# A change to a kernel

A Trainium2 kernel in raw Bass for eight cores. Each change is traced through the code before it is run; then its result is given, and at the end why.

## The inputs

From the reference program:

~~~python
kernel_name = 'mk_hybrid_d1_jaxref_r8_d144c7'
~~~

The reference program's inputs, by name, type and shape, before any split over the cores:

~~~text
L0_attn_a_x: float32 [4, 1024, 128]
L0_attn_a_ln1_w: float32 [128]
L0_attn_a_ln1_b: float32 [128]
L0_attn_a_ln2_w: float32 [128]
L0_attn_a_ln2_b: float32 [128]
L0_attn_a_time_decay: float32 [128]
L0_attn_a_time_first: float32 [128]
L0_attn_a_tmk: float32 [128]
L0_attn_a_tmv: float32 [128]
L0_attn_a_tmr: float32 [128]
L0_attn_a_att_kw: float32 [128, 128]
L0_attn_a_att_vw: float32 [128, 128]
L0_attn_a_att_rw: float32 [128, 128]
L0_attn_a_att_ow: float32 [128, 128]
L0_attn_a_f_tmk: float32 [128]
L0_attn_a_f_tmr: float32 [128]
L0_attn_a_f_kw: float32 [512, 128]
L0_attn_a_f_rw: float32 [128, 128]
L0_attn_a_f_vw: float32 [128, 512]
L0_attn_b_Wq: float32 [128, 128]
L0_attn_b_bq: float32 [128]
L0_attn_b_Wk: float32 [128, 128]
L0_attn_b_bk: float32 [128]
L0_attn_b_Wv: float32 [128, 128]
L0_attn_b_bv: float32 [128]
L0_attn_b_Wo: float32 [128, 128]
L0_attn_b_bo: float32 [128]
L0_attn_b_gamma: float32 [128]
L0_attn_b_beta: float32 [128]
L0_attn_b_rel_bias: float32 [16, 32, 32]
L0_ffn_gate: float32 [128, 8]
L0_ffn_W1: float32 [8, 128, 256]
L0_ffn_b1: float32 [8, 256]
L0_ffn_W2: float32 [8, 256, 128]
L0_ffn_b2: float32 [8, 128]
~~~

## The kernel

This version passes the check below. Parts that the changes do not touch are left out, as marked.

~~~python
from contextlib import ExitStack
import numpy as np
import concourse.bass as bass
from concourse import mybir
F32 = mybir.dt.float32
BF16 = mybir.dt.bfloat16
F32R = mybir.dt.float32r
ALU = mybir.AluOpType
ACT = mybir.ActivationFunctionType
AX = mybir.AxisListType
P = 128
CORES = 8
# ... lines 13 to 18 left out
CH = 512
NB = T // P
FB = 4
E, HB = 8, 2
# ... lines 23 to 42 left out
HALVES = 2
HQ, HS = NOWN // HALVES, SLOTS // HALVES
# ... lines 45 to 70 left out
(LN1W, LN1B, LN2W, LN2B, DECAY, FIRST, TMK, TMV, TMR, FTMK, FTMR, GAM, BET, BO, BQ, BK,
 BV, C_EPS, C_EPS2, C_ONE) = range(20)
def build(nc, x, w, out):
    with ExitStack() as ctx:
# ... lines 75 to 93 left out
        XP = sb("XP", [P, T])
# ... lines 95 to 121 left out
        negw, mix1, bqs = small[:, 0:1], small[:, 1:6], small[:, 6:7]
# ... lines 123 to 152 left out
        def vec(i):
            return at_col["vecs"][:, i:i + 1]
# ... lines 155 to 166 left out
        class Norm:
# ... lines 168 to 190 left out
            def pe_centre(self, e, c):
# ... lines 192 to 197 left out
                if self.own_first:
                    ps, blocks = (t.rearrange("p (a two n) -> p a two n", two=2, n=P) for t in (self.cent_ps(c), self.src(c)))
                    for side in range(2):
                        for k, part in enumerate(("centre_even", "centre_odd")):
                            m = e.matmul(ps[:, :, side, :], at_col[part], blocks[:, :, (side + k) % 2, :], start=(k == 0),
# ... lines 203 to 216 left out
            def act_scale(self, e, c):
# ... lines 218 to 222 left out
                if self.twice:
                    ins = e.activation(logs[:, 0, :], self.var_ps(c), ACT.Ln, scale=1.0 + EPS, bias=vec(C_EPS2))
                else:
                    ins = e.activation(logs[:, 0, :], self.var_ps(c), ACT.Ln, bias=vec(C_EPS))
                if self.keep:
                    ins = e.activation(logs[:, 1, :], self.var_ps(c), ACT.Ln, bias=vec(C_EPS))
# ... lines 229 to 231 left out
            def dve(self, e, c):
# ... lines 233 to 239 left out
                ins = e.tensor_tensor(dst, self.cent_ps(c), factors[:, 0, :], ALU.mult)
                if self.keep:
                    ins = e.tensor_tensor(self.keep(c), self.cent_ps(c), factors[:, 1, :], ALU.mult)
                ins.then_inc(self.normed, 1)
            def act_affine(self, e, c):
                e.wait_ge(self.normed, self.base + c + 1)
                e.activation(self.dst(c), self.bufs[c % self.nb][3], ACT.Identity, scale=vec(self.affine[0]),
                             bias=vec(self.affine[1])).then_inc(self.affined, 1)
# ... lines 248 to 263 left out
        class TimeMix:
# ... lines 265 to 290 left out
            def dve_prepare(self, e):
# ... lines 292 to 295 left out
                e.tensor_scalar(mix1, at_col["vecs"][:, TMK:FTMR + 1], -1.0, 1.0, ALU.mult, ALU.add)\
# ... lines 297 to 300 left out
                for m in range(3):
                    e.tensor_scalar(self.WM[:, m, 0, :], kvr[:, m, :], vec(TMK + m), None, ALU.mult)
                    last = e.tensor_scalar(self.WM[:, m, 1, :], kvr[:, m, :], mix1[:, m:m + 1], None, ALU.mult)
                last.then_inc(self.weights, 1)
            def act_prepare(self, e):
                e.activation(small[:, 7:8], vec(DECAY), ACT.Exp).then_inc(self.decay, 1)
                e.wait_ge(self.decay, 1)
                e.activation(negw, small[:, 7:8], ACT.Copy, scale=-1.0).then_inc(self.decay, 1)
            def pe_kvr(self, e, c):
# ... lines 310 to 319 left out
                for m, ps in enumerate((self.k(c), self.v(c), self.r_ps)):
                    for half, src in enumerate((self.hi(H, c), self.lo(H, c))):
                        last = e.matmul(ps, self.WM[:, m, half, :], src, start=(half == 0), stop=(half == 1),
# ... lines 323 to 333 left out
            def dve_exponents(self, e, c):
                ea, u = self.EA[c % 2], vec(FIRST)
# ... lines 336 to 340 left out
                e.tensor_tensor_scan(self.hi(self.PPC, c), negw.to_broadcast([P, TC]), self.k(c),
                                     self.PPC[:, c * TC:c * TC + 1], ALU.add, ALU.max).then_inc(self.max, 1)
# ... lines 343 to 345 left out
                e.scalar_tensor_tensor(out=self.PM[c % 2], in0=self.k(c), scalar=u, in1=self.lo(self.PPC, c),
                                       op0=ALU.add, op1=ALU.max).then_inc(self.pm, 1)
                e.scalar_tensor_tensor(out=ea[:, 0, :], in0=self.lo(self.PPC, c), scalar=negw,
                                       in1=self.hi(self.PPC, c), op0=ALU.add, op1=ALU.subtract)
                e.tensor_tensor(ea[:, 1, :], self.k(c), self.hi(self.PPC, c), ALU.subtract)
                e.wait_ge(self.pm, c + 1)
                e.scalar_tensor_tensor(out=ea[:, 3, :], in0=self.k(c), scalar=u, in1=self.PM[c % 2],
                                       op0=ALU.add, op1=ALU.subtract).then_inc(self.expo, 1)
            def pool_exponent(self, e, c):
                e.wait_ge(self.pm, c + 1)
                e.tensor_tensor(self.EA[c % 2][:, 2, :], self.lo(self.PPC, c), self.PM[c % 2],
                                ALU.subtract).then_inc(self.expo_pool, 1)
# ... lines 358 to 361 left out
            def dve_scans(self, e, c):
                ex = self.EA[c % 2]
                e.wait_ge(self.exped, c + 1)
                e.tensor_tensor(self.EV[c % 2], ex[:, 1, :], self.v(c), ALU.mult).then_inc(self.ev, 1)
                if c:
                    e.wait_ge(self.bb, c)
                e.tensor_tensor_scan(self.hi(self.BBC, c), ex[:, 0, :], ex[:, 1, :], self.BBC[:, c * TC:c * TC + 1],
                                     ALU.mult, ALU.add).then_inc(self.bb, 1)
# ... lines 370 to 372 left out
                e.tensor_tensor_scan(self.hi(self.AAC, c), ex[:, 0, :], self.EV[c % 2], self.AAC[:, c * TC:c * TC + 1],
                                     ALU.mult, ALU.add).then_inc(self.aa, 1)
                e.tensor_tensor(self.NV[c % 2], ex[:, 3, :], self.v(c), ALU.mult).then_inc(self.nv, 1)
            def pool_sums(self, e, c):
# ... lines 377 to 380 left out
                e.tensor_tensor(self.G3[c % 2], ex[:, 2, :], self.lo(self.BBC, c), ALU.mult).then_inc(self.den0, 1)
                e.wait_ge(self.den0, c + 1)
                e.tensor_tensor(self.G3[c % 2], self.G3[c % 2], ex[:, 3, :], ALU.add).then_inc(self.den, 1)
                e.wait_ge(self.aa, c + 1)
                e.tensor_tensor(self.G1[c % 2], ex[:, 2, :], self.lo(self.AAC, c), ALU.mult).then_inc(self.g, 1)
            def dve_den(self, e, c):
                e.wait_ge(self.sig, c + 1)
                e.wait_ge(self.den, c + 1)
                e.scalar_tensor_tensor(out=self.G3[c % 2], in0=self.SG[c % 2][:, 0, :], scalar=1.0, in1=self.G3[c % 2],
                                       op0=ALU.add, op1=ALU.mult).then_inc(self.num, 1)
                e.wait_ge(self.g, c + 1)
                e.wait_ge(self.nv, c + 1)
                e.tensor_tensor(self.NV[c % 2], self.NV[c % 2], self.G1[c % 2], ALU.add).then_inc(self.num, 1)
                e.wait_ge(self.num, 2 * c + 2)
                e.tensor_tensor(self.NV[c % 2], self.NV[c % 2], self.SG[c % 2][:, 1, :], ALU.mult).then_inc(self.numa, 1)
# ... lines 396 to 402 left out
            def dve_rw(self, e, c):
                e.wait_ge(self.inv, c + 1)
                e.wait_ge(self.numa, c + 1)
                e.tensor_tensor(self.G1[c % 2], self.NV[c % 2], self.RC[c % 2], ALU.mult).then_inc(self.rw, 1)
# ... lines 407 to 413 left out
            def dve_add(self, e, c):
                e.wait_ge(self.out, c + 1)
                e.tensor_tensor(tile(XP, c), self.o_ps, tile(XP, c), ALU.add).then_inc(self.added, 1)
        class ChannelMix:
# ... lines 418 to 430 left out
            def dve_prepare(self, e, _):
                e.wait_ge(s_c["cm"], 16)
                e.tensor_scalar(self.WR[:, 0, :], at_col["f_rw"], vec(FTMR), None, ALU.mult)
                e.tensor_scalar(self.WR[:, 1, :], at_col["f_rw"], mix1[:, 4:5], None, ALU.mult).then_inc(self.weights, 1)
            def dve_mix(self, e, c):
# ... lines 436 to 438 left out
                e.tensor_scalar(self.TK[c % 2], tile(H2, c), mix1[:, 3:4], None, ALU.mult).then_inc(self.tk, 1)
                e.wait_ge(self.tk, c + 1)
                e.scalar_tensor_tensor(out=self.XK[c % 2], in0=tile(H2, c, 1), scalar=vec(FTMK), in1=self.TK[c % 2],
                                       op0=ALU.mult, op1=ALU.add).then_inc(self.xk, 1)
# ... lines 443 to 468 left out
            def act_sigmoid(self, e, c):
# ... lines 470 to 478 left out
                e.activation(self.LG[c % 2], sg[:, 0, :], ACT.Ln, bias=vec(C_ONE)).then_inc(self.logged, 1)
                e.wait_ge(self.logged, c + 1)
                e.activation(self.LG[c % 2], self.LG[c % 2], ACT.Exp, scale=-1.0).then_inc(self.inv, 1)
            def dve_square(self, e, c):
                r = self.RL[c % 2][:, 0:2, :]
                e.wait_ge(self.relu, c + 1)
                e.tensor_tensor(r, r, r, ALU.mult).then_inc(self.sq_dve, 1)
            def pool_square(self, e, c):
                r = self.RL[c % 2][:, 2:4, :]
                e.wait_ge(self.relu, c + 1)
                e.tensor_tensor(r, r, r, ALU.mult).then_inc(self.sq_pool, 1)
            def pool_residual(self, e, c):
                e.wait_ge(tm.added, c + 1)
                e.tensor_tensor(tile(X, c), tile(X, c), tile(XP, c), ALU.add).then_inc(self.xs, 1)
# ... lines 493 to 504 left out
            def pool_sigmoid(self, e, c):
                t = self.SG[c % 2][:, 1, :]
                e.wait_ge(self.inv, c + 1)
                e.tensor_tensor(t, t, self.LG[c % 2], ALU.mult).then_inc(self.gate, 1)
            def dve_finish(self, e, c):
# ... lines 510 to 512 left out
                e.tensor_tensor(kv, self.o_ps, sigmoid, ALU.mult).then_inc(self.kv, 1)
                e.wait_ge(self.kv, c + 1)
                e.wait_ge(self.xs, c + 1)
                e.tensor_tensor(tile(X, c), kv, tile(X, c), ALU.add).then_inc(self.xa, 1)
# ... lines 517 to 520 left out
        class Experts:
# ... lines 522 to 546 left out
            def pool_lo(self, e, c):
                e.wait_ge(self.hi_in, self.t0 + c + 1)
                e.tensor_tensor(tile(h_lo, c), tile(self.h, c), tile(h_hi, c).bitcast(F32), ALU.subtract)\
# ... lines 550 to 565 left out
            def dve_gates(self, e, i):
# ... lines 567 to 585 left out
                def mark_first(marks, below):
                    step(e.scalar_tensor_tensor, out=KEY, in0=below, scalar=0.0, in1=order, op0=ALU.is_ge, op1=ALU.mult)
                    step(e.tensor_reduce, first, KEY, AX.X, ALU.max)
                    step(e.tensor_tensor, marks, KEY, over(first), ALU.is_equal)
                if part == 0:
                    e.wait_ge(self.logits, self.t0 + (q + 1) * CH // TC)
                    step(e.tensor_reduce, top, LG, AX.X, ALU.max)
                    step(e.tensor_tensor, LESS, LG, over(top), ALU.subtract)
                    mark_first(AT[:, 0], LESS)
                    step(e.scalar_tensor_tensor, out=REST, in0=AT[:, 0], scalar=NEVER, in1=LESS, op0=ALU.mult, op1=ALU.add)
                    step(e.tensor_reduce, diff, REST, AX.X, ALU.max)
                elif part == 1:
                    step(e.tensor_tensor, REST, REST, over(diff), ALU.subtract)
                    mark_first(AT[:, 1], REST)
                elif part == 2:
                    e.wait_ge(self.expd, self.q0 + q + 1)
                    step(e.tensor_scalar, both, ratio, 1.0, None, ALU.add)
                    step(e.reciprocal, pair_gates[:, 0], both)
                    step(e.tensor_tensor, pair_gates[:, 1], ratio, pair_gates[:, 0], ALU.mult)
                else:
                    e.wait_ge(self.zeroed, self.r0 + 1)
                    step(e.tensor_tensor, GATED, AT, pair_gates.unsqueeze(3).to_broadcast([P, 2, nb, E]), ALU.mult)
                    after_last()
                    e.tensor_tensor(PN, GATED[:, 0], GATED[:, 1], ALU.add)
                    step(e.tensor_tensor, G[:, :, 0:E], GATED[:, 0], GATED[:, 1], ALU.add)
                    step(e.tensor_tensor, KA, PN, G[:, :, 0:E], ALU.subtract)
                    step(e.tensor_copy, G[:, :, E:2 * E], KA)
                    step(e.tensor_tensor, G[:, :, 2 * E:3 * E], KA, G[:, :, E:2 * E], ALU.subtract)
# ... lines 614 to 631 left out
            def pe_z(self, e, s):
# ... lines 633 to 642 left out
                ps = self.z_ps[s % 2]
                for k in range(HB):
                    ks = slice(k * P, (k + 1) * P)
                    e.matmul(ps[:, k, :], w1_hi[:, ex, ks], h_hi[:, at], start=True, stop=False)
                    e.matmul(ps[:, k, :], w1_hi[:, ex, ks], h_lo[:, at], start=False, stop=False)
                    m = e.matmul(ps[:, k, :], w1_lo[:, ex, ks], h_hi[:, at], start=False, stop=True)
# ... lines 649 to 656 left out
            def act_relu(self, e, s):
# ... lines 658 to 661 left out
                for k in range(HB):
                    ins = e.activation(R[s % 2][:, k, :], self.z_ps[s % 2][:, k, :], ACT.Relu,
                                       bias=at_col["b1"][:, ex * HB + k:ex * HB + k + 1])
                ins.then_inc(self.relu, 1)
            def dve_gate(self, e, s):
# ... lines 667 to 671 left out
                for _, ks in self.cuts(s):
                    e.tensor_tensor(HGT[s % 2][:, ks, :], R[s % 2][:, ks, :],
                                    self.g_ps.unsqueeze(1).to_broadcast([P, ks.stop - ks.start, CH]),
                                    ALU.mult).then_inc(self.gated, 1)
# ... lines 676 to 690 left out
            def hid_lo_part(self, e, s, made):
                for i, ks in self.cuts(s):
                    e.wait_ge(self.hid_hi, self.s0 + s + i + 1)
                    e.tensor_tensor(HG_LO[:, s % NHG, ks, :], HGT[s % 2][:, ks, :], HG_HI[:, s % NHG, ks, :].bitcast(F32),
                                    ALU.subtract).then_inc(made, 1)
# ... lines 696 to 723 left out
            def dve_add(self, e, q):
                xc = self.x[:, q * CH:(q + 1) * CH]
                e.wait_ge(self.y, self.s0 + (q + 1) * E)
                e.tensor_tensor(xc, bank[self.yb[q]], xc, ALU.add).then_inc(self.added, 1)
# ... lines 728 to 760 left out
                        self.dve_gate(e, s + 1)
                    self.dve_hid_lo(e, s)
                    if s % E == E - 1 and s + 1 < self.steps:
                        self.dve_add(e, s // E)
        HALF = E // 2
        weight_parts = [[t[:, i * HALF:(i + 1) * HALF] for t in ts] for ts in ((w1_raw, w1_hi, w1_lo), (w2_raw, w2_hi, w2_lo))
                        for i in range(2)]
        def act_weights_hi(e, i):
            raw, hi, _ = weight_parts[i]
            if i % 2 == 0:
                e.wait_ge((s_w1, s_w2)[i // 2], 16)
            e.activation(hi, raw, ACT.Copy).then_inc(w_hi, 1)
        def dve_weights_lo(e, i):
            raw, hi, lo = weight_parts[i]
            e.wait_ge(w_hi, i + 1)
            e.tensor_tensor(lo, raw, hi.bitcast(F32), ALU.subtract).then_inc((w1_split, w2_split)[i // 2], 1)
        def dve_b2(e, _):
            e.wait_ge(s_c["f"], 16)
            n = [0]
            def step(ins):
                n[0] += 1
                ins.then_inc(b2_split, 1)
                e.wait_ge(b2_split, n[0])
            full = at_col["b2rep"]
            step(e.tensor_copy(b2p[:, :], full))
            for k in range(2):
                step(e.scalar_tensor_tensor(out=b2t[:, :], in0=b2p[:, :], scalar=at_col["b2_at"][:, k:k + 1],
                                            in1=(full, b2t[:, :])[k], op0=ALU.mult, op1=ALU.add))
                step(e.tensor_copy(b2p[:, :], b2t[:, :]))
        rel_mm, rel_read = sem("rel_product"), sem("rel_copied")
        rel_chain, rel_done = sem("rel_chain"), sem("rel_parts")
        rel_bank = (6, 7, 5, 6)
        def pe_rel(e, g):
            if g == 0:
                e.wait_ge(s_c["rel"], 16)
            if g == 3:
                e.wait_ge(rel_read, 1)
            e.matmul(bank[rel_bank[g]], rel[0:S, g * P:(g + 1) * P], grid[0:S, :], start=True, stop=True).then_inc(rel_mm, 1)
        def act_rel(e, g):
            e.wait_ge(rel_mm, g + 1 if g < 2 else HG)
            e.activation(RF[g], bank[rel_bank[g]], ACT.Copy, scale=GRID_SCALE).then_inc(rel_read, 1)
        def pool_rel(e, n):
            g, i = divmod(n, 4)
            f, p3 = RF[g], REL3[g]
            if n == 0:
                e.wait_ge(f1.parts, 2)
            if i == 0:
                e.wait_ge(rel_read, g + 1)
                e.tensor_scalar(p3[:, 0, :], f, 1.0, 1.0, ALU.mult, ALU.mult).then_inc(rel_chain, 1)
                return
            e.wait_ge(rel_chain, 3 * g + i)
            if i == 1:
                e.tensor_tensor(f, f, p3[:, 0, :], ALU.subtract).then_inc(rel_chain, 1)
            elif i == 2:
                e.tensor_scalar(p3[:, 1, :], f, 1.0, 1.0, ALU.mult, ALU.mult).then_inc(rel_chain, 1)
            else:
                e.tensor_tensor(p3[:, 2, :], f, p3[:, 1, :], ALU.subtract).then_inc(rel_done, 1)
        PR = [under_gated[:, i * 2 * CH:(i + 1) * 2 * CH].rearrange("p (a n) -> p a n", a=2) for i in range(NPR)]
        wk_space = work[:].rearrange("p a b c -> p (a b c)")
        wk_used = [0]
        def cut_work(n, dt=F32):
            a = wk_space[:, wk_used[0]:wk_used[0] + n]
            wk_used[0] += n
            assert wk_used[0] <= 4 * HB * CH
            return a if dt == F32 else a.bitcast(dt)
        dump = [[cut_work(CH // 2, BF16) for _ in range(2)] for _ in range(2)]
        NM = [cut_work(HS * HG).rearrange("p (s j) -> p s j", s=HS) for _ in range(2)]
        NU = [cut_work(HS * HG).rearrange("p (s j) -> p s j", s=HS) for _ in range(2)]
        NMAX = MAX_PARTS * HG
        N3 = [cut_work(HS * NMAX // 2, BF16).rearrange("p (s r) -> p s r", s=HS) for _ in range(2)]
        MXT = [cut_work(HQ // 2, BF16) for _ in range(2)]
        RCP = [cut_work(HS * HG).rearrange("p (s j) -> p s j", s=HS) for _ in range(2)]
        in_h = [[under_h[:, T * i + q * CH:T * i + (q + 1) * CH] for i in range(2)] for q in range(HALVES)]
        K3 = [[a[:, 0:CH // 2].bitcast(BF16), a[:, CH // 2:].bitcast(BF16), b[:, 0:CH // 2].bitcast(BF16)] for a, b in in_h]
        ATT = [b[:, CH // 2:].rearrange("p (s c) -> p s c", s=HS) for _, b in in_h]
        Q3 = [cst[g][:, 0:3 * HQ // 2].bitcast(BF16).rearrange("p (a n) -> p a n", a=3) for g in ("tm", "cm")]
        XO, HO = XP[:, 0:NOWN], XP[:, NOWN:T]
        KF = XP[:, 0:CH]
        QF = [HO[:, (1 - h) * HQ:(2 - h) * HQ] for h in range(HALVES)]
        OS = [X[:, i * CH:i * CH + HQ] for i in range(2)]
# ... lines 841 to 847 stand in the diff
        MAX_LATER = 2
        CHAIN, RATE = 9, 2.7
        pieces = [(u, i) for u, (half, _) in enumerate(GROUPS) for i in range(len(ITEMS[half]))]
        last_piece = [max(n for n, (v, _) in enumerate(pieces) if v == u) for u in range(len(GROUPS))]
        last_unit = [max(n for n, (v, _, _) in enumerate(UNITS) if v == u) for u in range(len(GROUPS))]
        entry = {0: [("centre", 1)], 2: [("variance", 1)], 6: [("norm", 1)], 8: [("values", 0)], 10: [("keys", 1)],
                 12: [("queries", 1)], 13: [("values", 1)], 16: [("bias", 0)]}
        events, made, late_maxima = [], [0], []
        def make_pieces(upto):
            while made[0] < min(upto, len(pieces)):
                n = made[0]
                events.extend((kind, 0, arg) for kind, arg in entry.get(n, ()))
                events.append(("piece", *pieces[n]))
                made[0] += 1
                final = made[0] == len(pieces)
                for u, at in enumerate(last_piece):
                    for i in range(PARTS):
                        if n == at + 1 + i // 2 or final and at + 1 + i // 2 > n:
                            events.append(("part", u, i))
                    turn_at = at + PARTS // 2 + MAX_LATER
                    if n == turn_at:
                        events.append(("max", u, 0))
                    elif final and turn_at > n:
                        late_maxima.append(u)
        first_unit = [min(n for n, (v, _, _) in enumerate(UNITS) if v == u) for u in range(len(GROUPS))]
        def due(n):
            return int(max(last_piece[u] + 1 + CHAIN - RATE * (m - n) for u, m in enumerate(first_unit) if m >= n or u == UNITS[int(n)][0]))
        done_with = {half: max(u for u, (h, _) in enumerate(GROUPS) if h == half) for half in range(HALVES)}
        for n in range(len(UNITS) + 9):
            if n < len(UNITS):
                for b in range(2):
                    make_pieces(due(n + b / 2))
                    events.append(("scores", UNITS[n][0], (n, b)))
                events.extend(("max", u, 0) for u in late_maxima)
                late_maxima.clear()
            if 2 <= n < len(UNITS) + 2:
                v, kk, ii = UNITS[n - 2]
                if ii == len(PACKS[GROUPS[v][0]][kk]) - 1:
                    events.append(("pv", v, kk))
            if n - 2 in last_unit:
                events.append(("copy_out", last_unit.index(n - 2), 0))
            if n - 4 in last_unit:
                events.append(("turn_out", last_unit.index(n - 4), 0))
            for half, u in done_with.items():
                if n - 6 == last_unit[u]:
                    events.append(("turn_att", u, half))
                if n - 7 == last_unit[u]:
                    events.append(("proj", u, half))
        RINGED = ("piece", "max", "keys", "queries", "bias", "turn_out", "turn_att", "proj")
        RING = (0, 4, 5)
        numbered, n = [], 0
        for ev in events:
            numbered.append((*ev, n))
            n += ev[0] in RINGED
        item_of = {ev[:3]: ev[3] for ev in numbered}
        pack_no = {}
        for u, k, _ in UNITS:
            pack_no.setdefault((u, k), len(pack_no))
        unit_no = {unit: n for n, unit in enumerate(UNITS)}
        PVB = bank[1]
        s_ps = (pair[1], pair[3])
        k_first, q_first = bank[5], bank[1]
        REL_LOADS = 16 * 3 * HG
        rel_rows = [slice(REL0 + p * SW, REL0 + (p + 1) * SW) for p in range(3)]
        def mask_rows(e, dst, q0, n, loaded):
            e.dma_start(dst[MASK0:MAX0].rearrange("p a b n -> p (a b) n"),
                        w["query_rows"][:, q0:q0 + n].unsqueeze(1).to_broadcast([2, NH, n])).then_inc(loaded, 16)
        def sp_attention_early(e):
            ln3.wait_normed(e, NT)
            e.wait_ge(w1_split, 2)
            e.wait_ge(w2_split, 2)
            keys = KK[REL0:REL0 + KEY_ROWS, :, :, :].rearrange("p a b n -> p (a b) n")
            e.dma_start(keys, w["key_rows"].unsqueeze(1).to_broadcast([KEY_ROWS, NH, T])).then_inc(A["key_rows"], 16)
            mask_rows(e, QL, 0, NOWN, A["mask_rows"])
            for g in range(HG):
                e.wait_ge(rel_done, g + 1)
                for p in range(3):
                    e.dma_start(QL[rel_rows[p], g, :, :], REL3[g][0:SW * HG, p, :]).then_inc(A["rel_ld"], 16)
        def sp_upper_bias(e):
            mask_rows(e, QU, NOWN, HQ, A["u_rel_ld"])
            for g in range(HG):
                for p in range(3):
                    e.dma_start(QU[rel_rows[p], g, :, :], REL3[g][(S - SW) * HG:, p, HQ:]).then_inc(A["u_rel_ld"], 16)
        def act_attention_early(e):
            e.activation(bqs, vec(BQ), ACT.Copy, scale=SCALE).then_inc(A["bqs"], 1)
        def pool_attention_early(e):
            ln3.wait_normed(e, NT)
            e.memset(VS[:, :, VG:VG + 32], 0.0)
            e.memset(VS[:, :, 0:VG].rearrange("p g (k w) -> p g k w", w=VW)[:, :, :, D:VW], 1.0).then_inc(A["prep"], 1)
        own = at_col["own"]
# ... lines 938 to 944 stand in the diff
            e.tensor_scalar(other_x, two[:, :, 1, :], own[:, 1:2], 1.0, ALU.mult, ALU.mult).then_inc(A["own_x"], 1)
            e.wait_ge(A["own_x"], 2)
            e.tensor_tensor(d, d, other_x, ALU.add).then_inc(A["own_x"], 1)
        wq = at_col["wqkv"].rearrange("p (m n) -> p m n", m=3)
        def pe_keys(e, h, ps=k_first, made=A["k_mm"]):
            if h == 0:
                e.wait_ge(s_c["at"], 16)
            ln4.wait_done(e, h + 1)
            e.matmul(ps, wq[:, 1, :], H[:, h * CH:(h + 1) * CH], start=True, stop=True).then_inc(made, 1)
# ... lines 954 to 969 stand in the diff
            e.matmul(ps[:, 0:HQ], wq[:, 0, :], own_h, start=True, stop=True).then_inc(made, 1)
        def act_queries(e, h, ps=q_first, made=(A["q_mm"], 1)):
            if h == 0:
                e.wait_ge(A["bqs"], 1)
# ... lines 974 to 987 stand in the diff
            for i in range(NB // HALVES):
                b = h * NB // HALVES + i
                m = e.matmul(PVB[:, i * P:(i + 1) * P], H[:, b * P:(b + 1) * P], wq[:, 2, :],
                             start=True, stop=True, skip_group_check=True)
            m.then_inc(A["v_mm"], 1)
        def act_values(e, h):
            e.wait_ge(A["prep"], 1)
            e.wait_ge(A["v_mm"], h + 1)
            for i in range(NB // HALVES):
                b = h * NB // HALVES + i
                dst = VS[:, :, b * HG * VW:(b + 1) * HG * VW].rearrange("p g (j w) -> p g j w", w=VW)[:, :, :, 0:D]
                src = PVB[:, i * P:(i + 1) * P].rearrange("p (g j d) -> p g j d", g=HG, j=HG)
                ins = e.activation(dst, src, ACT.Copy)
            ins.then_inc(A["vs"], 1)
        bias_out = small[:, 7:8]
        def sp_keys(e, h):
            if h == 0:
                e.wait_ge(A["key_rows"], 16)
            for p in range(3):
# ... lines 1007 to 1013 stand in the diff
        def lower_queries(h):
            return QL[:, :, :, h * HQ:(h + 1) * HQ]
        def query_rows(e, h, p, dst, loaded):
# ... lines 1017 to 1029 stand in the diff
            query_rows(e, 0, 1, lower_queries(0), A["q2_ld"])
        def sp_upper_queries(e):
            for p in range(3):
                query_rows(e, 1, p, QU, A["u_ld"])
        def sp_maxima(e, u):
            half, g = GROUPS[u]
            e.wait_ge(A["mxt"], u + 1)
            for dst in (lower_queries(half)[MAX0:ROWS, g], QU[MAX0:ROWS, g])[:1 + half]:
                e.dma_start(dst, MXT[u % 2][0:NMAX, :]).then_inc(nm_ld[u], 16)
        def query_columns(half, g, j, upper, q0, n):
            return (QU[:, g, j] if upper else lower_queries(half)[:, g, j])[:, q0:q0 + n]
        def pe_attention(e):
            e.wait_ge(A["key_rows"], 16)
            e.wait_ge(A["mask_rows"], 16)
            e.wait_ge(A["rel_ld"], REL_LOADS)
            e.wait_ge(A["k_ld"], 16 * 6)
            e.wait_ge(A["q0_ld"], 16 * 3)
            e.wait_ge(A["q_ld"], 16)
            e.wait_ge(A["q2_ld"], 16 * 2)
            e.wait_ge(f1.gated, f1.steps)
            e.wait_ge(A["k_split"], 1)
            e.wait_ge(A["q_f32"], 1)
            for kind, u, arg, no in numbered:
                half, g = GROUPS[u]
                if kind in RINGED:
                    bk = bank[RING[no % len(RING)]]
                    if no >= len(RING):
                        e.wait_ge(A["free"], no - len(RING) + 1)
                if kind == "piece":
                    if (half, g, arg) == (1, 0, 0):
                        e.wait_ge(A["k_ld"], 16 * 12)
                        e.wait_ge(A["q1_ld"], 16 * 6)
                        e.wait_ge(A["u_ld"], 16 * 6)
                        e.wait_ge(A["u_rel_ld"], REL_LOADS + 16)
                    for j, slot, k0, n, c0, _ in ITEMS[half][arg]:
                        m = e.matmul(bk[:, c0:c0 + n], query_columns(half, g, j, k0 >= CH, slot * P, P)[0:MAX0],
                                     KK[0:MAX0, g, j, k0:k0 + n], start=True, stop=True, skip_group_check=True)
                    m.then_inc(A["ready"], 1)
                elif kind == "max":
                    e.wait_ge(A["n3"], u + 1)
                    for i in range(HS):
                        m = e.transpose(bk.bitcast(BF16)[0:NMAX, i * P:(i + 1) * P], N3[u % 2][:, i, :], at_col["ident16"])
                    m.then_inc(A["ready"], 1)
                elif kind == "centre":
                    ln4.pe_centre(e, arg)
                elif kind == "variance":
                    ln4.pe_var(e, arg)
                elif kind == "keys":
                    pe_keys(e, arg, bk, A["ready"])
                elif kind == "queries":
                    pe_queries(e, arg, bk, A["ready"])
                elif kind == "values":
                    pe_values(e, arg)
                elif kind == "bias":
                    e.matmul(bk[:, 0:1], at_col["wo"], vec(BV), start=True, stop=True).then_inc(A["ready"], 1)
                elif kind == "scores":
                    no_unit, b = arg
                    _, k, i = UNITS[no_unit]
                    if b == 0 and no_unit == first_unit[u]:
                        e.wait_ge(nm_ld[u], 16 * (1 + half))
                    if b == 0 and no_unit >= 2:
                        e.wait_ge(A["exps"], no_unit - 1)
                    ps = s_ps[no_unit % 2][:, b, :]
                    for j, kb, q0, n, c0 in PACKS[half][k][i][b]:
                        masked = kb >= 4 * half and kb % 2 == 0
                        m = e.matmul(ps[:, c0:c0 + n], KK[0:ROWS, g, j, kb * P:(kb + 1) * P],
                                     query_columns(half, g, j, kb >= 4, q0, n)[0:ROWS], start=True, stop=not masked,
                                     skip_group_check=True)
                        if masked:
                            m = e.matmul(ps[:, c0:c0 + P], at_col["ident16"],
                                         at_col["mask_t"], start=False, stop=True, skip_group_check=True)
                    m.then_inc(A["scores"], 1)
                elif kind == "pv":
                    if u == 0 and arg == 0:
                        e.wait_ge(A["vs"], 2)
                    if arg == 0 and u:
                        e.wait_ge(A["os"], u)
                    pack = PACKS[half][arg]
                    e.wait_ge(A["exps"], unit_no[u, arg, len(pack) - 1] + 1)
                    parts = [(i, b, *part) for i, unit in enumerate(pack) for b, bk in enumerate(unit) for part in bk]
                    for i, b, j, kb, q0, n, c0 in sorted(parts, key=lambda p: (p[3], p[2])):
                        v0 = (kb * HG + j) * VW
                        m = e.matmul(PVB[32 * j:32 * j + 32, q0:q0 + n], VS[:, g, v0:v0 + 32],
                                     PR[unit_no[u, arg, i] % NPR][:, b, c0:c0 + n], start=(kb == 0),
                                     stop=(kb == 4 * half + 3), skip_group_check=True)
                    m.then_inc(A["pv"], 1)
                elif kind == "turn_out":
                    e.wait_ge(A["os"], u + 1)
                    for i in range(HS):
                        m = e.transpose(bk[:, i * P:(i + 1) * P], OS[u % 2][:, i * P:(i + 1) * P], at_col["ident"])
                    m.then_inc(A["ready"], 1)
                elif kind == "turn_att":
                    e.wait_ge(A["free"], item_of["turn_out", u, 0] + 1)
                    for i in range(HS):
                        m = e.transpose(bk[:, i * P:(i + 1) * P], ATT[half][:, i, :], at_col["ident"])
                    m.then_inc(A["ready"], 1)
                elif kind == "proj":
                    e.wait_ge(A["free"], item_of["turn_att", u, half] + 1)
                    e.matmul(bk[:, 0:HQ], at_col["wo"], ATTT[:, half * HQ:(half + 1) * HQ], start=True, stop=True)\
                        .then_inc(A["ready"], 1)
        def dve_attention(e):
            for kind, u, arg, no in numbered:
                half, g = GROUPS[u]
                if kind in RINGED:
                    bk = bank[RING[no % len(RING)]]
                    e.wait_ge(A["ready"], no + 1)
                if kind == "piece":
                    for i, (j, slot, k0, n, c0, masked) in enumerate(ITEMS[half][arg]):
                        dst = (NU if k0 >= CH else NM)[u % 2][:, slot, j:j + 1]
                        if masked:
                            if no >= 2:
                                e.wait_ge(A["free"], no - 1)
                            ins = e.tensor_tensor_reduce(dump[no % 2][i][:, 0:n], bk[:, c0:c0 + n], at_col["mask"][:, CH - n:],
                                                         1.0, 1e8 * NEG, ALU.add, ALU.max, dst)
                        else:
                            ins = e.tensor_reduce(dst, bk[:, c0:c0 + n], AX.X, ALU.max)
                    ins.then_inc(A["free"], 1)
                elif kind == "part":
                    dve_max_part(e, u, arg)
# ... lines 1149 to 1158 stand in the diff
                elif kind == "max":
                    if u >= 2:
                        e.wait_ge(nm_ld[u - 2], 16 * (1 + GROUPS[u - 2][0]))
                    e.tensor_copy(MXT[u % 2][0:NMAX, :], bk.bitcast(BF16)[0:NMAX, 0:HQ]).then_inc(A["mxt"], 1)
                    e.wait_ge(A["mxt"], u + 1)
                    e.sem_inc(A["free"], 1)
                elif kind == "turn_out":
                    v = bk[:, 0:HQ].rearrange("p (s j w) -> p s j w", s=HS, j=HG)
                    e.reciprocal(RCP[u % 2].unsqueeze(3), v[:, :, :, D:VW]).then_inc(A["rc"], 1)
                    e.wait_ge(A["rc"], u + 1)
                    o = ATT[half][:, :, g * 32:(g + 1) * 32].rearrange("p s (j d) -> p s j d", j=HG)
                    e.tensor_tensor(o, v[:, :, :, 0:D], RCP[u % 2].unsqueeze(3).to_broadcast([P, HS, HG, D]),
                                    ALU.mult).then_inc(A["free"], 1)
                elif kind == "turn_att":
                    e.tensor_copy(ATTT[:, half * HQ:(half + 1) * HQ], bk[:, 0:HQ]).then_inc(A["free"], 1)
                elif kind == "proj":
                    e.wait_ge(A["own_x"], 3)
                    e.scalar_tensor_tensor(out=tile(XO, half), in0=bk[:, 0:HQ], scalar=bias_out, in1=tile(XO, half),
                                           op0=ALU.add, op1=ALU.add).then_inc(A["att_done"], 1)
                    e.wait_ge(A["att_done"], 1 + sum(v < u for v in done_with.values()))
                    e.sem_inc(A["free"], 1)
        def dve_max_part(e, u, i):
            nm, nu, n3, n3c = NM[u % 2], NU[u % 2], N3[u % 2], A["n3c"]
            part = [n3[:, :, k * HG:(k + 1) * HG] for k in range(MAX_PARTS)]
            if i:
                e.wait_ge(n3c, (PARTS - 1) * u + i)
            if i == 0:
                e.wait_ge(A["free"], last_item[u] + 1)
                if u >= 2:
                    e.wait_ge(A["mxt"], u - 1)
                if GROUPS[u][0]:
                    e.tensor_tensor(nm, nm, nu, ALU.max).then_inc(n3c, 1)
                else:
                    e.sem_inc(n3c, 1)
            elif i == 1:
                e.tensor_scalar(part[0], nm, -1.0, None, ALU.mult).then_inc(n3c, 1)
            elif i == 2:
                e.scalar_tensor_tensor(out=part[1], in0=nm, scalar=-1.0, in1=part[0], op0=ALU.mult,
                                       op1=ALU.subtract).then_inc(n3c, 1)
            else:
                e.sem_inc(A["n3"], 1)
        last_item = [item_of["piece", u, len(ITEMS[half]) - 1] for u, (half, _) in enumerate(GROUPS)]
        def act_attention(e):
            for kind, u, arg, no in numbered:
                if kind == "keys":
                    act_keys(e, arg, bank[RING[no % len(RING)]], (A["ready"], no + 1))
                elif kind == "queries":
                    act_queries(e, arg, bank[RING[no % len(RING)]], (A["ready"], no + 1))
                elif kind == "values":
                    act_values(e, arg)
                elif kind == "scores" and arg[1] == 1:
                    n = arg[0]
                    e.wait_ge(A["scores"], 2 * (n + 1))
                    if n >= NPR:
                        e.wait_ge(A["pv"], pack_no[UNITS[n - NPR][:2]] + 1)
                    e.activation(PR[n % NPR], s_ps[n % 2][:, :, :], ACT.Exp).then_inc(A["exps"], 1)
                elif kind == "copy_out":
                    half = GROUPS[u][0]
                    e.wait_ge(A["pv"], pack_no[u, len(PACKS[half]) - 1] + 1)
                    if u == 0:
                        e.wait_ge(A["own_x"], 3)
                    if u >= 2:
                        e.wait_ge(A["ready"], item_of["turn_out", u - 2, 0] + 1)
                    e.activation(OS[u % 2], PVB[:, 0:HQ], ACT.Copy).then_inc(A["os"], 1)
        ln1 = Norm("ln1", NT, lambda c: tile(X, c), lambda c: tile(H, c, 1), lambda e, c: e.wait_ge(s_x[c], 16),
                   (0, 1, 0, 1), twice=True, affine=(LN1W, LN1B), keep=lambda c: tile(XP, c))
        tm = TimeMix()
        ln2 = Norm("ln2", NT, lambda c: tile(XP, c), lambda c: tile(H2, c, 1), lambda e, c: e.wait_ge(tm.added, c + 1),
                   (1,) * NT, affine=(LN2W, LN2B), bank_free=lambda e, c: ln1.wait_normed(e, NT), bufs=[LN2_BUFS])
        cm = ChannelMix()
        ln3 = Norm("ln3", NT, lambda c: tile(X, c), lambda c: tile(XP, c), lambda e, c: e.wait_ge(cm.xa, c + 1),
                   (0,) * NT, bank_free=lambda e, c: ln1.wait_normed(e, NT))
        f1 = Experts("f1", XP[:, :], T, ln3, X[:, :], (1, 0),
                     lambda e, s: e.wait_ge((tm.added, cm.relu)[s], NT),
                     lambda e, q: (ln2, ln3)[q].wait_normed(e, NT))
        def ln4_ready(e, c):
            e.wait_ge(s_c["at"], 16)
            e.wait_ge(f1.turned_s, 2)
            e.wait_ge(f1.added, c + 1)
        ln4 = Norm("ln4", HALVES, lambda c: chunk(X, c), lambda c: chunk(H, c), ln4_ready,
                   (1, 6), twice=True, affine=(GAM, BET), after=ln1, bufs=WIDE_BUFS, width=CH, var_banks=(5, 7), own_first=True)
        ln5 = Norm("ln5", NOWN // TC, lambda c: tile(XO, c), lambda c: tile(X, c),
                   lambda e, c: e.wait_ge(A["att_done"], c + 1), (1, 2), after=ln3)
# ... lines 1242 to 1347 left out
        def _(e):
            tm.dve_prepare(e)
            for stage, c in woven(
# ... lines 1351 to 1361 left out
                    (f1.dve_add, 107.94, 133.46), (ln4.dve, 116.27), (dve_keys, 121.62), (dve_queries, 124.46)):
# ... lines 1363 to 1389 left out
    after = np.where(np.arange(P)[None, :] > np.arange(P)[:, None], NEG, 0.0).astype(np.float32)
# ... lines 1391 to 1416 left out
def layouts(inp):
# ... lines 1418 to 1422 left out
    A, Bt, F = "L0_attn_a_", "L0_attn_b_", "L0_ffn_"
    consts = np.tile(np.array([EPS, EPS * EPS, 1.0, 0.0, 0.0], np.float32), (P, 1))
    vecs = [a[A + k] for k in VECS] + [a[Bt + k] for k in ("gamma", "beta", "bo")] \
        + [by_width(a[Bt + k]) for k in ("bq", "bk")] + [a[Bt + "bv"]]
# ... lines 1427 to 1472 left out
~~~

## The check

Each version is built for the chip and then run in the instruction-level simulator with its race detector on. The run must end, and the outputs must be finite and agree with the reference within bounds. A version can fail by a data race, a semaphore race, a deadlock, NaN or inf, wrong values, a read of memory that it has not written, or a refusal by the build. The simulator fills memory that was never written with NaN and refuses most reads of bytes that still belong to an earlier tile. The race detector takes semaphore waits and drains, with what follows from them, as order. Queue order serves between TensorE's matmuls and transposes, except in the row-tile case below; on another engine it does not order a compute instruction's write after an earlier compute instruction's read, whatever the distance. It also counts as data races, when nothing orders them, two engines on one PSUM bank and 32-partition quadrant, reads included; two matmuls from different row tiles of one tiling mode into one bank and quadrant; and two Pool instructions in which different Q7 cores both read or both write the same 16 partitions, the cores being counted from each operand's start partition. A wait on an engine's compute instruction covers its earlier compute instructions. Most reads of SBUF or PSUM bytes last written under another tensor's name are refused, padding included.

## Change 1, to the kernel above

~~~diff
--- before.py
+++ after.py
@@ -841,7 +841,7 @@
         ATTT = H[:, 0:NOWN]
         a_names = ("own_x", "k_mm", "k_hi", "k_split", "q_mm", "q_f32", "q_split", "vs", "prep", "v_mm", "q0_ld", "q_ld", "q1_ld", "q2_ld",
                    "k_ld", "u_ld", "rel_ld", "u_rel_ld", "key_rows", "mask_rows", "ready", "free", "n3", "n3c", "mxt", "scores", "exps", "pv",
-                   "os", "rc", "att_done", "bqs")
+                   "os", "rc", "att_done", "bqs", "k_f32", "k_split_2", "q_split_2")
         A = {n: sem(f"at_{n}") for n in a_names}
         nm_ld = [sem(f"at_max_rows{u}_loaded") for u in range(len(GROUPS))]
         PARTS = 4
@@ -938,7 +938,6 @@
         other_x = cut_work(NOWN).rearrange("p (s n) -> p s n", n=P)
         def pool_own_x(e):
             e.wait_ge(f1.added, 2)
-            e.wait_ge(A["k_split"], 6)
             d, two = (t.rearrange(r, n=P, **k) for t, r, k in (
                 (XO, "p (s n) -> p s n", {}), (X[:, :], "p (s two n) -> p s two n", {"two": 2})))
             e.tensor_scalar(d, two[:, :, 0, :], own[:, 0:1], 1.0, ALU.mult, ALU.mult).then_inc(A["own_x"], 1)
@@ -954,16 +953,26 @@
         def act_keys(e, h, ps=k_first, made=(A["k_mm"], 1)):
             e.wait_ge(*made)
             e.activation(K3[h][0], ps, ACT.Identity, bias=vec(BK)).then_inc(A["k_hi"], 1)
-        def dve_keys(e, h, ps=k_first):
-            e.wait_ge(A["k_hi"], h + 1)
             if h:
                 e.wait_ge(A["k_split"], 3)
-            e.scalar_tensor_tensor(out=KF, in0=ps, scalar=vec(BK), in1=K3[h][0], op0=ALU.add,
-                                   op1=ALU.subtract).then_inc(A["k_split"], 1)
-            e.wait_ge(A["k_split"], 3 * h + 1)
-            e.tensor_copy(K3[h][1], KF).then_inc(A["k_split"], 1)
-            e.wait_ge(A["k_split"], 3 * h + 2)
-            e.tensor_tensor(K3[h][2], KF, K3[h][1], ALU.subtract).then_inc(A["k_split"], 1)
+                e.activation(KF, ps, ACT.Identity, bias=vec(BK)).then_inc(A["k_f32"], 1)
+        def dve_keys(e, _):
+            k3, split = K3[0], A["k_split"]
+            e.wait_ge(A["k_hi"], 1)
+            e.scalar_tensor_tensor(out=KF, in0=k_first, scalar=vec(BK), in1=k3[0], op0=ALU.add,
+                                   op1=ALU.subtract).then_inc(split, 1)
+            e.wait_ge(split, 1)
+            e.tensor_copy(k3[1], KF).then_inc(split, 1)
+            e.wait_ge(split, 2)
+            e.tensor_tensor(k3[2], KF, k3[1], ALU.subtract).then_inc(split, 1)
+        def pool_keys(e):
+            k3, split = K3[1], A["k_split_2"]
+            e.wait_ge(A["k_f32"], 1)
+            e.tensor_tensor(KF, KF, k3[0], ALU.subtract).then_inc(split, 1)
+            e.wait_ge(split, 1)
+            e.tensor_scalar(k3[1], KF, 1.0, 1.0, ALU.mult, ALU.mult).then_inc(split, 1)
+            e.wait_ge(split, 2)
+            e.tensor_tensor(k3[2], KF, k3[1], ALU.subtract).then_inc(split, 1)
         def pe_queries(e, h, ps=q_first, made=A["q_mm"]):
             ln4.wait_done(e, h + 1)
             own_h = H[:, h * CH:(h + 1) * CH].rearrange("p (s two n) -> p s two n", two=2, n=P)[:, :, 0, :]
@@ -974,14 +983,22 @@
             e.wait_ge(*made)
             e.activation(Q3[h][:, 0, :], ps[:, 0:HQ], ACT.Identity, bias=bqs, scale=SCALE)
             e.activation(QF[h], ps[:, 0:HQ], ACT.Identity, bias=bqs, scale=SCALE).then_inc(A["q_f32"], 1)
-        def dve_queries(e, h):
-            n, q3 = 3 * h, Q3[h]
-            e.wait_ge(A["q_f32"], h + 1)
-            e.tensor_tensor(QF[h], QF[h], q3[:, 0, :], ALU.subtract).then_inc(A["q_split"], 1)
-            e.wait_ge(A["q_split"], n + 1)
-            e.tensor_copy(q3[:, 1, :], QF[h]).then_inc(A["q_split"], 1)
-            e.wait_ge(A["q_split"], n + 2)
-            e.tensor_tensor(q3[:, 2, :], QF[h], q3[:, 1, :], ALU.subtract).then_inc(A["q_split"], 1)
+        def dve_queries(e, _):
+            q3, split = Q3[0], A["q_split"]
+            e.wait_ge(A["q_f32"], 1)
+            e.tensor_tensor(QF[0], QF[0], q3[:, 0, :], ALU.subtract).then_inc(split, 1)
+            e.wait_ge(split, 1)
+            e.tensor_copy(q3[:, 1, :], QF[0]).then_inc(split, 1)
+            e.wait_ge(split, 2)
+            e.tensor_tensor(q3[:, 2, :], QF[0], q3[:, 1, :], ALU.subtract).then_inc(split, 1)
+        def pool_split_queries(e):
+            q3, split = Q3[1], A["q_split_2"]
+            e.wait_ge(A["q_f32"], 2)
+            e.tensor_tensor(QF[1], QF[1], q3[:, 0, :], ALU.subtract).then_inc(split, 1)
+            e.wait_ge(split, 1)
+            e.tensor_scalar(q3[:, 1, :], QF[1], 1.0, 1.0, ALU.mult, ALU.mult).then_inc(split, 1)
+            e.wait_ge(split, 2)
+            e.tensor_tensor(q3[:, 2, :], QF[1], q3[:, 1, :], ALU.subtract).then_inc(split, 1)
         def pe_values(e, h):
             if h:
                 e.wait_ge(A["vs"], 1)
@@ -1007,7 +1024,7 @@
                 if p == 0:
                     e.wait_ge(A["k_hi"], h + 1)
                 else:
-                    e.wait_ge(A["k_split"], 3 * h + p + 1)
+                    e.wait_ge(A[("k_split", "k_split_2")[h]], p + 1)
                 for r in [r for r in range(TERMS) if K_PARTS[r] == p]:
                     dst = KK[r:QK_ROWS:TERMS].rearrange("p a b n -> p (a b) n")[:, :, h * CH:(h + 1) * CH]
                     e.dma_start(dst, K3[h][p]).then_inc(A["k_ld"], 16)
@@ -1017,13 +1034,15 @@
             if p == 0:
                 e.wait_ge(A["q_f32"], h + 1)
             else:
-                e.wait_ge(A["q_split"], 3 * h + p + 1)
+                e.wait_ge(A[("q_split", "q_split_2")[h]], p + 1)
             for r in [r for r in range(TERMS) if Q_PARTS[r] == p]:
                 e.dma_start(dst[r:QK_ROWS:TERMS].rearrange("p a b n -> p (a b) n"), Q3[h][:, p, :]).then_inc(loaded, 16)
         def act_query_rows(e, _):
             query_rows(e, 0, 0, lower_queries(0), A["q0_ld"])
         def pool_queries(e):
             query_rows(e, 0, 2, lower_queries(0), A["q_ld"])
+            pool_keys(e)
+            pool_split_queries(e)
             for p in range(3):
                 query_rows(e, 1, p, lower_queries(1), A["q1_ld"])
         def sp_queries(e):
@@ -1149,10 +1168,10 @@
                 elif kind == "norm":
                     ln4.dve(e, arg)
                 elif kind == "keys":
-                    dve_keys(e, arg, bk)
+                    e.wait_ge(A["k_f32"], 1)
                     e.sem_inc(A["free"], 1)
                 elif kind == "queries":
-                    dve_queries(e, arg)
+                    e.wait_ge(A["q_f32"], 2)
                     e.sem_inc(A["free"], 1)
                 elif kind == "bias":
                     e.tensor_tensor(bias_out, bk[:, 0:1], vec(BO), ALU.add).then_inc(A["free"], 1)
~~~

### Trace

1. The diff, hunk by hunk:
 - `a_names` gains semaphores `k_f32`, `k_split_2` and `q_split_2`.
 - `pool_own_x` loses `e.wait_ge(A["k_split"], 6)`; it writes XO and then `other_x`.
 - `act_keys` for h=1 also writes KF from PSUM. `dve_keys` becomes half 0 only, and new `pool_keys` splits half 1.
 - `dve_queries` becomes half 0 only, and new `pool_split_queries` splits half 1 on QF[1] and Q3[1].
 - `sp_keys` selects `k_split` or `k_split_2` with threshold p+1.
 - `query_rows` selects `q_split` or `q_split_2`; `pool_queries` calls both new splitters before the half-1 row DMAs.
 - In `dve_attention`, "keys" becomes a wait on `k_f32` ≥ 1 and a `sem_inc` of `free`; "queries" becomes a wait on `q_f32` ≥ 2 and a `sem_inc`.

2. Operands. The Pool instructions touch KF (in XP), QF[1] (in HO), K3[1] (in `under_h`) and Q3[1] (in `cst["cm"]`), none of them PSUM. The PSUM read moved to ACT: `e.activation(KF, ps, ACT.Identity, bias=vec(BK))`, which is legal. The Pool cast `tensor_scalar(..., 1.0, 1.0, mult, mult)` has the form already used in `pool_rel`. All are legal.

3. KF for half 1. DVE's half-0 `tensor_tensor(k3[2], KF, ...)` brings `k_split` to 3, and ACT waits for 3 before writing KF. Pool waits `k_f32` ≥ 1, which also covers the earlier ACT write of K3[1][0]. Pool then raises `k_split_2` to 1, 2 and 3, with waits for 1 and 2 between dependent steps. The values are the same as before: (k+b) − hi, a bf16 copy, then the remainder. SP waits p+1 = 2 for part 1 and 3 for part 2, which match.

4. QF[1]. ACT's two activations end with `q_f32` = 2. Pool waits 2, then steps `q_split_2` through 1, 2 and 3. The `query_rows` waits of 2 and 3 match. On half 0, `q_split` reaches 3 and is waited at 2 and 3, as before.

5. Does the removed `k_split` 6 wait leave XO exposed? XO and KF share the start of XP. `pool_keys` ends with a KF read that raises `k_split_2` to 3 with no immediate Pool wait. Queue order alone does not order a later Pool write after it. However, `pool_split_queries` waits `q_split_2` ≥ 1, raised by a later Pool instruction, and that covers the KF read. If `pool_own_x` follows `pool_queries`, the write is ordered. The order of those calls is in lines left out, so nothing is charged here.

6. Does Pool's longer chain deadlock with ACT? `copy_out` for u=0 waits `own_x` 3, which may now need `q_f32` 2. In the event list, `due(0)` is at least last_piece[0] + 10, since u=0 has first unit 0. Queries are emitted before piece 12, so they come ahead of the first "scores", and therefore ahead of `copy_out`, once last_piece[0] is at least 3. PE's opening wait `q_ld` ≥ 16 is fed by the DMA standing before `pool_keys`. No cycle appears in the printed lines.

7. The bank of "keys" and "queries" on release. The `k_f32` ≥ 1 wait covers both ACT reads of the keys bank, because the K3[1][0] activation is earlier on ACT. `q_f32` ≥ 2 covers both query reads. So each item's own bank is free when `free` is raised.

8. What about the increments of `free` before it? An ordinary piece attaches its increment to a DVE instruction: `ins.then_inc(A["free"], 1)`. The "keys" and "queries" increments are `e.sem_inc`, a semaphore operation. The Trainium skill (PSUM page) states that such operations run on the sequencer, which waits only for dispatch of earlier engine instructions. A stand-alone increment can therefore fire while the previous reduction still runs.

9. Before the change, `dve_keys(e, arg, bk)` waited on `k_split` values raised by DVE instructions issued after the previous piece. `dve_queries` did the same with `q_split`. A wait on DVE's own later instruction covers the earlier piece, so its `free` increment came first. Both waits left with the moved code. The new waits are on ACT increments.

10. Does ACT's increment imply the previous piece finished? Call the queries item `no`. PE issues it after `e.wait_ge(A["free"], no - len(RING) + 1)`, which is no − 2, so items up to no − 3 are done. Item no − 1 is not required by PE, by ACT's `ready` no+1, or by `ln4.wait_done` 2, whose DVE "norm" event stands before piece 6. A masked previous piece waits only `free` ≥ no − 1, which covers up to item no − 2. Item no − 1 stays open.

11. Which item stands just before? "keys" precedes piece 10 and "queries" precedes piece 12. Between piece 11 and "queries" a "part" or "max" could fall, and both contain DVE self-waits. `ITEMS` is left out. With six pieces in group 0, for instance, "max" for u=0 lands after piece 9 (5 + 2 + 2) and shields "keys". If group 1 also ends at 11, its parts come only after piece 12, so "queries" follows piece 11 directly. Those piece counts are an assumption. Both events being shielded would take a coincidence.

12. Consequence. PE's item no + 2 waits `free` ≥ no. That count should be items 0 to no − 1. With the bare `sem_inc`, items 0 to no − 2 plus the queries increment also give no. Different increments can meet the wait. PE may then write ring bank (no + 2) mod 3, which equals (no − 1) mod 3, while DVE still reduces piece 11 from it.

13. Other `sem_inc` uses of `free`: "max" first waits `mxt` u+1, and "proj" first waits `att_done`, both raised by DVE. They stay closed. Only the two altered branches lack a self-wait.

14. Weighing. The split arithmetic, thresholds and KF reuse close. The two `free` increments likely do not both close: where no DVE self-wait stands between, the order between an attached increment and the following `sem_inc` is lost, whatever the timing. The first report is expected as a semaphore race on `at_free`; the bank conflict is its data side. The doubt lies in the hidden item layout and in how the detector orders a sequencer increment behind an engine instruction.

Verdict before the run: it fails with a semaphore race (chance of passing: 27 in 100).

### Result

The version failed with a semaphore race.

~~~text
SemaphoreRace: DVE (I-2942) increments semaphore 143:at_free from 14 to 15 and is not ordered after PE (I-1488)'s wait for it >= 13, which can be met by DVE (I-3418) (incremented it to 13) and also by this update: on hardware the wait may pass after either.
~~~

## Trying a fix

Steps 8 to 12 found this. The bare `e.sem_inc` lets increments of `at_free` around "queries" swap, so I-2942's step from 14 to 15 stays unordered with PE's wait for 13 and with I-3418. Both branches need a DVE self-wait on `free` ≥ `no`.

~~~diff
--- before.py
+++ after.py
@@ -1170,7 +1170,9 @@
                 elif kind == "keys":
                     e.wait_ge(A["k_f32"], 1)
+                    e.wait_ge(A["free"], no)
                     e.sem_inc(A["free"], 1)
                 elif kind == "queries":
                     e.wait_ge(A["q_f32"], 2)
+                    e.wait_ge(A["free"], no)
                     e.sem_inc(A["free"], 1)
                 elif kind == "bias":
~~~

Every ring item adds one to `free`, always on DVE, so `no` counts exactly the items before this one. The wait needs only DVE's own earlier increments and cannot close a cycle; later increments follow it. No count changes. The remaining risk is a second fault hidden behind this one, such as XO against KF after the removed `k_split` wait, though Pool's `q_split_2` waits appear to cover it. Chance of passing: 87 in 100.

The patched version passed the check.

The run confirms that waiting for `free` ≥ `no` on DVE clears the report; the patched version was not run on a chip. It cures the fault and keeps the moved splits. DVE gives up going past the "queries" increment while an earlier piece runs. "Both branches need" is not proven: no run tested either alone, and if "max" directly precedes "keys", as the likely layout has it, its `mxt` wait already covers the earlier items.

## Why change 1 failed

The deciding rule is on the Trainium skill's PSUM page: a sequencer increment waits for dispatch of earlier engine instructions, not for their completion. Before the change, waits on `k_split` and `q_split`, raised by later DVE instructions, proved the earlier pieces done. ACT's increments prove only the items up to `no` − 3. The reported wait for 13 should count items 0 to 12, but item 14's bare increment can stand in for item 12's. A chip is exposed too: PE could write a bank that DVE still reads. The failing version was not run on a chip.

The trace in hindsight. The verdict was right. Steps 8 and 9 decided it, by the sequencer increment and the lost DVE self-waits; step 10's finding that item no − 1 stays open also holds.

Step 10 is false in "waits only `free` ≥ no − 1, which covers up to item no − 2". The piece before has number no − 1, so its wait is for no − 2 and covers items up to no − 3. Item no − 2 is open as well. Step 12 therefore names only the wait of item no + 2; with queries as item 14, the reported wait belongs to item no + 1.

Step 11 rested on assumed piece counts from the omitted `ITEMS`. Its layout gives queries as item 14, which agrees with the message but is not proven by it.

Step 5 left the Pool call order open, yet the version before the change settles it. There `pool_own_x` waited for `k_split` 6, which needs PE's "keys", and PE first needs `q_ld` from `pool_queries`. So `pool_own_x` comes after `pool_queries`, and the patched version draws no report on XO.

To carry over. When work moves off an engine and leaves a stand-alone `sem_inc` on a shared counting semaphore, check that some wait still orders it after that engine's earlier attached increments, or after the waits that count them; a wait on another engine's result may prove only an older count.
